# A change to a kernel

A Trainium2 kernel in raw Bass. Each change is traced through the code before it is run; then its result is given, and at the end why.

## The inputs

From the reference program:

~~~python
kernel_name = 'mk_cond_seq_d4_seqx_r4_4fd675'
~~~

The reference program's inputs, by name, type and shape:

~~~text
x: float32 [8, 256, 288]
cond_1152: float32 [8, 288]
L0_cond_P: float32 [288, 64]
L0_cond_W: float32 [2016, 288]
L0_cond_b: float32 [2016]
L1_cond_W_qkv: float32 [288, 864]
L1_cond_b_qkv: float32 [864]
L1_cond_W_proj: float32 [288, 288]
L1_cond_b_proj: float32 [288]
L1_cond_W_fc1: float32 [288, 1152]
L1_cond_b_fc1: float32 [1152]
L1_cond_W_fc2: float32 [1152, 288]
L1_cond_b_fc2: float32 [288]
L1_cond_W_ada: float32 [288, 1728]
L1_cond_b_ada: float32 [1728]
L2_cond_qkv_w: float32 [288, 864]
L2_cond_qkv_b: float32 [864]
L2_cond_out_w: float32 [288, 288]
L2_cond_out_b: float32 [288]
L2_cond_w1: float32 [288, 1152]
L2_cond_b1: float32 [1152]
L2_cond_w2: float32 [1152, 288]
L2_cond_b2: float32 [288]
L2_cond_ada_w: float32 [288, 1728]
L2_cond_ada_b: float32 [1728]
L3_cond_w_adaln: float32 [288, 1728]
L3_cond_b_adaln: float32 [1728]
L3_cond_w_qkv: float32 [288, 864]
L3_cond_b_qkv: float32 [864]
L3_cond_w_proj: float32 [288, 288]
L3_cond_b_proj: float32 [288]
L3_cond_w_gate: float32 [288, 4]
L3_cond_w1: float32 [4, 288, 1152]
L3_cond_b1: float32 [4, 1152]
L3_cond_w2: float32 [4, 1152, 288]
L3_cond_b2: float32 [4, 288]
~~~

## The kernel

This version passes the check below. Parts that the changes do not touch are left out, as marked.

~~~python
from contextlib import ExitStack
import concourse.bass as bass
from concourse import mybir
F32 = mybir.dt.float32
F32R = mybir.dt.float32r
I32 = mybir.dt.int32
ALU = mybir.AluOpType
ACT = mybir.ActivationFunctionType
AX = mybir.AxisListType
B, T, C = 8, 256, 288
P = 128
KC = 96
KT = C // KC
H, HD, HP = 16, 18, 32
G = H * HP // P
HJ = P // HP
LT = T // P
NEXT_AT = 10
PSLOTS = 3
F = 4 * C
FT = F // P
E = 4
LAYERS = 3
D = 64
NSK = D * (D - 1) // 2
CB = 2
CHUNKS = B // CB
CT = CB * LT
CN = CB * T
LN_EPS = 1e-6
SCALE = float(HD) ** -0.5
ONE = HD
WTILE, WROWS = 16, NSK // 16
TAYLOR = 14
EXP_NORM = 2.0
SQUARINGS = 17
QR_ALONE = 8
QR_SERIES = TAYLOR // 2
QR_SQUARED = D // 2 - QR_ALONE - QR_SERIES
assert QR_SQUARED == SQUARINGS
QR_C1, QR_C2 = 2 * QR_ALONE, 2 * (QR_ALONE + QR_SERIES)
RSQRT_SEED = 1597463007.0
MODS = 6 * C
SCRATCH_E = FT * C + KT * F
def build(nc, a):
    ctx = ExitStack()
    with ctx:
        def sb(name, shape, dt=F32):
            return ctx.enter_context(nc.sbuf_tensor(name, shape, dt))
        def sem(name):
            return ctx.enter_context(nc.semaphore(name))
        x_sb = sb("x_sb", [P, B * LT, C])
        wexp = sb("wexp", [P, E * SCRATCH_E])
        wq = sb("wq", [KC, KT, H, HP])
        wk = sb("wk", [KC, KT, H, HP])
        wv = sb("wv", [KC + 1, KT, C])
        wp = sb("wp", [KC + 1, KT, C])
        work = sb("work", [P, FT * CN])
        q_r = sb("q_r", [P, G, T], F32R)
        k_r = sb("k_r", [P, G, T], F32R)
        q_lo = sb("q_lo", [P, G, T], F32R)
        kz = sb("kz", [P, HJ, T], F32R)
        kz_lo = sb("kz_lo", [P, HJ, T], F32R)
        v_sb = sb("v_sb", [P, LT, H, HP])
        nmax = sb("nmax", [P, LT, H, HP])
        o_tok = sb("o_tok", [P, LT, C])
        o_t = sb("o_t", [KC + 1, KT, T])
# ... lines 68 to 87 left out
        q_t = work[:, 0:G * T].rearrange("p (g t) -> p g t", g=G)
        k_t = work[:, G * T:2 * G * T].rearrange("p (g t) -> p g t", g=G)
        p_t = work[:, 2 * G * T:2 * G * T + PSLOTS * LT * T].rearrange("p (r m t) -> p r m t", r=PSLOTS, m=LT)
        o_at = 2 * G * T + PSLOTS * LT * T
# ... lines 92 to 97 left out
        def early(parts, n):
            v = wexp[0:parts, pos[0]:pos[0] + n]
            pos[0] += n
            assert pos[0] <= E * SCRATCH_E
            return v
# ... lines 103 to 107 left out
        def early2(parts, n, at=[0]):
            v = work[0:parts, at[0]:at[0] + n]
            at[0] += n
            return v
        def square8(v):
            return v.rearrange("p a c -> p (a c)")[:, 0:B * D]
        cond_sb = early2(B, C)
        silu_sb = early2(B, C)
        mods_sb = early2(B, MODS)
        at_q = early2(D, C)
        p_nat = early2(KC, KT * D).rearrange("p (k d) -> p k d", k=KT)
        v_nat = early2(KC, KT * D).rearrange("p (k d) -> p k d", k=KT)
        u_nat = early2(KC, KT * D).rearrange("p (k d) -> p k d", k=KT)
        u_t = early2(D, C)
        vt_q = early2(D, C)
        aup = square8(xn[0:D, 0:2, :])
        ant = square8(xn[0:D, 2:4, :])
        ex = square8(acc[0:D, 0:2, :])
        ex_t = square8(acc[0:D, 2:4, :])
        ident8 = early2(D, B * D)
        smask = early2(D, D)
        nsm = o_tok[0:D, :, :].rearrange("p l c -> p (l c)")
        nn, nnt, pmt, tv1, nscr, vd1 = [nsm[:, i * D:(i + 1) * D] for i in range(6)]
        sq_junk = h_t[0:D, 0, 0:C]
        dot_junk = h_t[0:D, 1, 0:C]
        l0_x = [h_t[0:KC, :, 0:T], o_t[0:KC, :, :]]
        l0_z = [h_t[0:D, 0, T:2 * T], nsm[:, 0:T]]
        l0_zr = [h_t[0:D, 1, T:2 * T], nsm[:, T:2 * T]]
        rmi = [h_t[0:D, 2, T:T + P], gate[0:D, 0, 0:P]]
        q_small = [sc_small[:, i:i + 1] for i in range(26)]
        (esel, piv, rcol, sdot, sn, sng, y0, sgnh, nb2, pivh, dd, vpiv, uu, ww, nbv, ddv, kcol, krec, dg, rd, ry, rdd, zero, unused, tiny, rcolh) = q_small[:26]
        e_small = gm[0:D, :, :, :].rearrange("p a b c -> p (a b c)")
        nrow, cur, cur2, esc, eflag = [e_small[:, i * B:(i + 1) * B] for i in range(5)]
        nmx8 = e_small[0:B, 40:41]
        nrep = e_small[0:B, 48:48 + D]
        emask = ctx.enter_context(nc.sbuf_tensor("emask", [D, B], I32))
        ps = ctx.enter_context(nc.psum_tensor("ps", [P, 8, 512], F32))
        mods_d = nc.dram_tensor("mods_scratch", (LAYERS, B, MODS), F32).ap()
        def hps(unit_k):
            return ps[0:KC, unit_k // 2, (unit_k % 2) * T:(unit_k % 2 + 1) * T]
        def l0_ps(u, k):
            return ps[0:KC, 6 * u + k // 2, (k % 2) * T:(k % 2 + 1) * T]
        max_bank = [(2, 4)[h % 2] if h < H // 2 else 2 + h % 4 for h in range(H)]
        max_before = [max([i for i in range(h) if max_bank[i] == max_bank[h]], default=None) for h in range(H)]
        names = """l_x l_p l_w0 l_b0 l_cond l_aw l_ab l_aup l_attnw l_bqk l_mlpw0 l_mlpw1 l_mlpw2 l_mlpw3 l_mlpw4 l_mlpw5 l_gate l_mods l_out l_wg
            m_tanh c_ident c_init c_fix d_chain
            e_silu e_sT e_sTo e_wT e_wTo e_v e_vo e_mod e_modo e_modT e_modTo
            q_pT q_vb q_sn q_sq q_at q_vT q_vTo q_g q_no q_n q_u q_uo q_rt q_rtd
            x_up x_ant x_nr x_nro x_h x_ho x_rT x_sq x_sqo
            z_in z_xT z_xTo z_z z_zo z_zr z_zro z_d z_x z_rm
            n_xn n_T n_h
            t_qk t_qe t_v t_ve t_mx t_mxd t_nm t_nma t_s t_exp t_pv t_pve t_o t_on t_oT t_oTe t_pr t_xd t_lo t_kz
            m_f1 m_gelu m_f2 m_upd m_lg m_lge m_lt m_cw""".split()
        s = {n: sem(n) for n in names}
        N_INIT = 13
        block = ctx.enter_context(nc.Block())
        L = [dict(ada="L1_cond_W_ada", adab="L1_cond_b_ada", qkv="L1_cond_W_qkv", qkvb="L1_cond_b_qkv",
                  proj="L1_cond_W_proj", projb="L1_cond_b_proj", w1="L1_cond_W_fc1", b1="L1_cond_b_fc1",
                  w2="L1_cond_W_fc2", b2="L1_cond_b_fc2"),
             dict(ada="L2_cond_ada_w", adab="L2_cond_ada_b", qkv="L2_cond_qkv_w", qkvb="L2_cond_qkv_b",
                  proj="L2_cond_out_w", projb="L2_cond_out_b", w1="L2_cond_w1", b1="L2_cond_b1",
                  w2="L2_cond_w2", b2="L2_cond_b2"),
             dict(ada="L3_cond_w_adaln", adab="L3_cond_b_adaln", qkv="L3_cond_w_qkv", qkvb="L3_cond_b_qkv",
                  proj="L3_cond_w_proj", projb="L3_cond_b_proj", w1="L3_cond_w1", b1="L3_cond_b1",
                  w2="L3_cond_w2", b2="L3_cond_b2")]
        experts = [[0], [1], [0, 1, 2, 3]]
        passes = [CHUNKS * sum(len(experts[i]) for i in range(l)) for l in range(LAYERS + 1)]
        units_a = [l * 2 * B for l in range(LAYERS)]
        units_m = [u + B for u in units_a]
        ATTN_DMAS = 2 * KT + 4
        MLP_DMAS = 4
        order_mlp = [(0, 0, 0), (1, 0, 1), (2, 2, 2), (2, 3, 3), (2, 0, 0), (2, 1, 1)]
        @block.sync
        def _(sp):
            sp.dma_start(cond_sb, a["cond_1152"]).then_inc(s["l_cond"], 16)
            sp.dma_start(p_nat, a["L0_cond_P"].rearrange("(k p) d -> p k d", p=KC)).then_inc(s["l_p"], 16)
            sp.dma_start(w0_nat, a["L0_cond_W"].rearrange("(t p) c -> p t c", p=WROWS)).then_inc(s["l_w0"], 16)
            sp.dma_start(bias_b, a["L0_cond_b"].partition_broadcast(B)).then_inc(s["l_b0"], 16)
            sp.dma_start(ada_w, a[L[0]["ada"]].rearrange("(k p) n -> p k n", p=KC)).then_inc(s["l_aw"], 16)
            sp.dma_start(x_sb[:, 0:B * LT, :], a["x"].rearrange("b (l p) c -> p (b l) c", p=P)).then_inc(s["l_x"], 16)
            def attention_weights(l):
                qkv = a[L[l]["qkv"]]
                for k in range(KT):
                    for which, w in ((0, wq), (1, wk)):
                        sp.dma_start(w[:, k, :, 0:HD],
                                     qkv[k * KC:(k + 1) * KC, which * C:(which + 1) * C].rearrange("p (h d) -> p h d", d=HD)
                                     ).then_inc(s["l_attnw"], 16)
                sp.dma_start(wv[0:KC, :, :], qkv[:, 2 * C:3 * C].rearrange("(k p) n -> p k n", p=KC)).then_inc(s["l_attnw"], 16)
                sp.dma_start(wv[KC:KC + 1, KT - 1, :], a[L[l]["qkvb"]][2 * C:3 * C].rearrange("(o n) -> o n", o=1)
                             ).then_inc(s["l_attnw"], 16)
                sp.dma_start(wp[0:KC, :, :], a[L[l]["proj"]].rearrange("(k p) n -> p k n", p=KC)).then_inc(s["l_attnw"], 16)
                sp.dma_start(wp[KC:KC + 1, KT - 1, :], a[L[l]["projb"]].rearrange("(o n) -> o n", o=1)
                             ).then_inc(s["l_attnw"], 16)
                for j in range(HJ):
                    for which in range(2):
                        src = a[L[l]["qkvb"]][which * C:(which + 1) * C].rearrange("(g j d) -> j d g", g=G, j=HJ)[j]
                        sp.dma_start(bqk[j * HP:j * HP + HD, which, :], src, allow_slow_non_contiguous=True
                                     ).then_inc(s["l_bqk"], 16)
            def mlp_weights(n):
                l, e, buf = order_mlp[n]
                w1, w2, b1, b2 = (a[L[l][n]] for n in ("w1", "w2", "b1", "b2"))
                if l == 2:
                    w1, w2, b1, b2 = w1[e], w2[e], b1[e], b2[e]
                sp.dma_start(w1_sb[buf], w1.rearrange("(k p) f -> p k f", p=KC)).then_inc(s[f"l_mlpw{n}"], 16)
                sp.dma_start(w2_sb[buf], w2.rearrange("(f p) c -> p f c", p=P)).then_inc(s[f"l_mlpw{n}"], 16)
                sp.dma_start(b1_sb[:, buf, :], b1.rearrange("(f p) -> p f", p=P), allow_slow_non_contiguous=True
                             ).then_inc(s[f"l_mlpw{n}"], 16)
                sp.dma_start(b2_sb[:, buf, :], b2.partition_broadcast(P)).then_inc(s[f"l_mlpw{n}"], 16)
# ... lines 216 to 240 left out
            for l in range(LAYERS):
                if l:
                    sp.wait_ge(s["m_upd"], passes[l] * CT + 2)
                with sp.Fori(0, B) as b:
                    t = b + l * B
                    sp.wait_ge(s["t_xd"], t * LT + 1)
                    sp.dma_start(gate[:, 0, :], mods_d[l, b, 2 * C:3 * C].partition_broadcast(P)).then_inc(s["l_gate"], 16)
                sp.wait_ge(s["t_xd"], (l + 1) * B * LT + 1)
                if l + 1 < LAYERS:
                    attention_weights(l + 1)
# ... lines 251 to 267 left out
        def _(pool):
# ... lines 269 to 273 left out
            pool.affine_select(out=smask, in_=smask, compare_op=ALU.is_gt, fill=0.0, base=0,
                               pattern=[[1, D]], channel_multiplier=-1).then_inc(s["c_init"], 1)
            pool.memset(kz[:].bitcast(F32), 0.0).then_inc(s["c_init"], 1)
            pool.memset(kz_lo[:].bitcast(F32), 0.0).then_inc(s["c_init"], 1)
            pool.memset(wq[:], 0.0).then_inc(s["c_init"], 1)
            pool.memset(wk[:], 0.0).then_inc(s["c_init"], 1)
# ... lines 280 to 287 left out
        def _(act):
# ... lines 289 to 291 left out
            for n in range(12):
                act.wait_ge(s["e_wT"], n + 1)
                act.activation(w0_t[:, n // 4, (n % 4) * 4 * WROWS:(n % 4 + 1) * 4 * WROWS],
                               ps[0:KC, 1 + n % 4, 0:4 * WROWS], ACT.Copy).then_inc(s["e_wTo"], 1)
            for turns, c0 in ((QR_ALONE, 0), (QR_SERIES, QR_C1), (QR_SQUARED, QR_C2)):
                with act.Fori(0, turns) as m:
# ... lines 298 to 305 left out
            act.activation(ddv, ddv, ACT.Sqrt).then_inc(s["q_rtd"], 1)
            with act.Fori(0, B // 2) as pair:
                for u in range(2):
                    act.wait_ge(s["z_xT"], pair * 2 + u + 1)
                    for k in range(KT):
                        last = act.activation(l0_x[u][:, k, :], l0_ps(u, k), ACT.Copy)
                    last.then_inc(s["z_xTo"], 1)
                for u in range(2):
                    act.wait_ge(s["z_z"], pair * 2 + u + 1)
                    act.activation(l0_z[u], ps[0:D, 2 + u, 0:T], ACT.Copy).then_inc(s["z_zo"], 1)
                for u in range(2):
                    act.wait_ge(s["z_zr"], pair * 2 + u + 1)
                    act.activation(l0_zr[u], ps[0:D, 4 + u, 0:T], ACT.Copy).then_inc(s["z_zro"], 1)
            def modulate(l, phase, unit, idx, cb):
                act.wait_ge(s["n_T"], unit + 1)
                for k in range(KT):
                    last = act.activation(h_t[0:KC, k, cb * T:(cb + 1) * T], hps(k), ACT.Identity,
                                          bias=mod_t[:, l, 2 * phase, k, bass.ds(idx, 1)],
                                          scale=mod_t[:, l, 2 * phase + 1, k, bass.ds(idx, 1)])
                last.then_inc(s["n_h"], 1)
            for l in range(LAYERS):
                if l == 0:
                    act.wait_ge(s["e_modTo"], 2 * LAYERS)
                    act.wait_ge(s["l_mods"], 16 * LAYERS)
                act.wait_ge(s["l_bqk"], 16 * 2 * HJ * (l + 1))
                if l == 0:
                    modulate(l, 0, units_a[l], 0, 0)
                def output_transposed(t):
                    act.wait_ge(s["t_oT"], t + 1)
                    for k in range(KT):
                        last = act.activation(o_t[0:KC, k, :], hps(k), ACT.Copy)
                    last.then_inc(s["t_oTe"], 1)
                def turn(b, first=False, last_turn=False):
                    t = b + l * B
                    for half in range(2):
                        for which, tile, rounded in ((0, q_t, q_r[:]), (1, k_t, k_r[:])):
                            act.wait_ge(s["t_qk"], t * 4 + half * 2 + which + 1)
                            for g in (2 * half, 2 * half + 1):
                                for to in (rounded, tile):
                                    last = act.activation(to[:, g, :], ps[:, 2 + 2 * which + half, (g % 2) * T:(g % 2 + 1) * T],
                                                          ACT.Identity, bias=bqk[:, which, g:g + 1], scale=1.0)
                            last.then_inc(s["t_qe"], 1)
                            if half == 1 and which == 0 and not first:
                                output_transposed(t - 1)
                    for lt in range(LT):
                        act.wait_ge(s["t_v"], t * LT + lt + 1)
                        act.activation(v_sb[:, lt, :, 0:HD], ps[:, 6 + lt, 0:C].rearrange("p (h d) -> p h d", h=H), ACT.Copy
                                       ).then_inc(s["t_ve"], 1)
                    for h in range(H):
                        act.wait_ge(s["t_s"], t * H + h + 1)
                        if h >= PSLOTS:
                            act.wait_ge(s["t_pv"], t * H + h - PSLOTS + 1)
                        act.activation(p_t[:, h % PSLOTS, :, :], ps[:, 2 + h % HJ, :].rearrange("p (m t) -> p m t", m=LT),
                                       ACT.Exp, scale=SCALE).then_inc(s["t_exp"], 1)
                        if h == NEXT_AT + 1 and not last_turn:
                            modulate(l, 0, b + units_a[l] + 1, b + 1, 0)
                        for i in range(CB):
                            if h == NEXT_AT + 1 + 3 * i and last_turn:
                                modulate(l, 1, units_m[l] + i, i, i)
                        if h == H // 2 + 3:
                            act.wait_ge(s["t_pv"], t * H + H // 2)
                            act.activation(o_pad[:, 0:2, :].rearrange("p g t -> p (g t)"), ps[:, 6, :], ACT.Copy
                                           ).then_inc(s["t_pve"], 1)
                    act.wait_ge(s["t_pv"], t * H + H)
                    act.activation(o_pad[:, 2:4, :].rearrange("p g t -> p (g t)"), ps[:, 7, :], ACT.Copy
                                   ).then_inc(s["t_pve"], 1)
                turn(0, first=True)
                with act.Fori(1, B - 1) as b:
                    turn(b)
                turn(B - 1, last_turn=True)
                output_transposed((l + 1) * B - 1)
                ne = len(experts[l])
                for n in mlp_loads[l]:
                    act.wait_ge(s[f"l_mlpw{n}"], 16 * MLP_DMAS)
                def chunk(c, last_chunk=False):
                    if l == 2:
                        act.wait_ge(s["m_lg"], c + 1)
                        act.activation(lg4, ps[0:E, 7, :], ACT.Copy).then_inc(s["m_lge"], 1)
                        act.wait_ge(s["m_cw"], c + 1)
                        act.activation(gm[:, 5, :, 0], gm[:, 4, :, 0], ACT.Tanh, scale=0.5).then_inc(s["m_tanh"], 1)
                    for ei, e in enumerate(experts[l]):
                        n = c * ne + passes[l] + ei
                        for m in range(FT):
                            act.wait_ge(s["m_f1"], n * FT + m + 1)
                            act.activation(mid[:, m, :], ps[:, 2 + m % 3, :], ACT.Gelu_apprx_tanh,
                                           bias=b1_sb[:, e, m:m + 1], scale=1.0).then_inc(s["m_gelu"], 1)
                    if not last_chunk:
                        for i in range(CB):
                            modulate(l, 1, c * CB + units_m[l] + CB + i, c * CB + CB + i, i)
                    elif l + 1 < LAYERS:
                        modulate(l + 1, 0, units_a[l + 1], 0, 0)
                with act.Fori(0, CHUNKS - 1) as c:
                    chunk(c)
                chunk(CHUNKS - 1, last_chunk=True)
        @block.vector
        def _(dve):
            V = nc.vector
            chain = {"base": 0, "n": 0}
            def link(ins):
                chain["n"] += 1
                ins.then_inc(s["d_chain"], 1)
                dve.wait_ge(s["d_chain"], chain["base"] + chain["n"])
            class Turns:
                def __init__(self, n, per):
                    self.n, self.per = n, per
                def __enter__(self):
                    self.start = chain["base"] + chain["n"]
                    self.loop = dve.Fori(0, self.n)
                    i = self.loop.__enter__()
                    chain["base"], chain["n"] = i * self.per + self.start, 0
                    return i
                def __exit__(self, *e):
                    if e[0] is None:
                        assert chain["n"] == self.per, (chain["n"], self.per)
                    r = self.loop.__exit__(*e)
                    chain["base"], chain["n"] = self.start + self.n * self.per, 0
                    return r
            dve.wait_ge(s["c_init"], N_INIT)
            V.memset(v_sb[:, :, :, HD:HD + 1], 1.0).then_inc(s["c_fix"], 1)
            V.memset(tiny, 1e-36).then_inc(s["c_fix"], 1)
            link(V.tensor_reduce(kone[:], ident[:, ONE::HP], AX.X, ALU.add))
            V.tensor_scalar(bqk[:, 1, :], bqk[:, 1, :], kone[:, 0:1], None, ALU.add).then_inc(s["c_fix"], 1)
            V.memset(o_t[KC:KC + 1, :, :], 1.0).then_inc(s["c_fix"], 1)
# ... lines 429 to 432 left out
            last.then_inc(s["c_fix"], 1)
            dve.sem_inc(s["t_xd"], 1)
            dve.sem_inc(s["m_upd"], 2)
            dve.wait_ge(s["e_sT"], 1)
# ... lines 437 to 485 left out
            QR_LINKS = 2 * 8
# ... lines 487 to 491 left out
            dve.wait_ge(s["x_up"], 1)
            link(V.tensor_tensor(ant, ps[0:D, 3, :], aup, ALU.subtract))
            V.tensor_reduce(nrow, ant.rearrange("p (b d) -> p b d", b=B), AX.X, ALU.add, apply_absolute_value=True
                            ).then_inc(s["x_ant"], 1)
# ... lines 496 to 521 left out
            def square(i):
                dve.wait_ge(s["x_sqo"], i + 1)
                link(V.tensor_scalar(emask[:], cur2, EXP_NORM, None, ALU.is_gt))
                mask = emask[:].unsqueeze(2).broadcast_to((D, B, D))
                dve.wait_ge(s["x_sq"], i * 2 + 2)
                halved = V.tensor_scalar(cur2, cur2, 0.5, None, ALU.mult)
                V.copy_predicated(ex.rearrange("p (b d) -> p b d", b=B), mask,
                                  ps[0:D, 3, :].rearrange("p (b d) -> p b d", b=B))
                V.copy_predicated(ex_t.rearrange("p (b d) -> p b d", b=B), mask,
                                  ps[0:D, 4, :].rearrange("p (b d) -> p b d", b=B)).then_inc(s["x_sqo"], 1)
                link(halved)
# ... lines 533 to 536 left out
            dve.wait_ge(s["x_sqo"], SQUARINGS + 1)
            link(V.tensor_tensor(ex, ex, ident8, ALU.subtract))
            link(V.scalar_tensor_tensor(vt_q[:, 0:D], ident[0:D, 0:D], nbv, vt_q[:, 0:D], ALU.mult, ALU.add))
            V.reciprocal(ddv, ddv).then_inc(s["q_rt"], 1)
# ... lines 541 to 553 left out
            link(V.tensor_copy(nnt, ps[0:D, 1, 0:D]))
            V.tensor_tensor(pmt, ident[0:D, 0:D], nnt, ALU.subtract).then_inc(s["q_no"], 1)
            for r in range(5):
                dve.wait_ge(s["q_n"], 2 + 2 * r)
# ... lines 558 to 569 left out
            def l0_in(pair):
                for u in range(2):
                    b = pair * 2 + u
                    V.tensor_copy(xn[:, u * LT:(u + 1) * LT, :], x_sb[:, bass.ds(b * LT, LT), :]).then_inc(s["z_in"], 1)
                for u in range(2):
                    V.tensor_copy(rmi[u][:, 0:D], ex[:, bass.ds((pair * 2 + u) * D, D)])
                    V.tensor_copy(rmi[u][:, D:P], ex[:, bass.ds((pair * 2 + u) * D, D)]).then_inc(s["z_rm"], 1)
# ... lines 577 to 585 left out
            def layer_norm(tile, n, unit):
# ... lines 587 to 589 left out
                link(ins)
                link(V.tensor_tensor(dm, st[:, 0:n, 1], st[:, 0:n, 4], ALU.subtract))
                link(V.tensor_tensor(m2, st[:, 0:n, 1], st[:, 0:n, 4], ALU.add))
                link(V.tensor_tensor(q, st[:, 0:n, 2], st[:, 0:n, 5], ALU.add))
# ... lines 594 to 598 left out
                    link(V.tensor_tensor(y2, y, y, ALU.mult))
                    link(V.scalar_tensor_tensor(z, v, -0.5, y2, ALU.mult, ALU.mult))
                    link(V.scalar_tensor_tensor(y, z, 1.5, y, ALU.add, ALU.mult))
                link(V.scalar_tensor_tensor(nmr, m2, -0.5, y, ALU.mult, ALU.mult))
                for i in range(n):
                    ins = V.tensor_scalar(xn[:, i, :], x_sb[:, bass.ds(tile + i, 1), :].rearrange("p o c -> p (o c)"),
                                          y[:, i:i + 1], nmr[:, i:i + 1], ALU.mult, ALU.add)
                    if i % LT == LT - 1:
                        ins.then_inc(s["n_xn"], 1)
            LN_LINKS = 18
            for l in range(LAYERS):
                if l == 0:
                    layer_norm(0, LT, units_a[l])
                def normalise(t):
                    for lt in range(LT):
                        dve.wait_ge(s["t_o"], t * LT + lt + 1)
                        op = ps[:, 6 + lt, :].rearrange("p (h e) -> p h e", h=H)
                        link(V.reciprocal(rcp[:, lt, :], op[:, :, ONE]))
                        V.tensor_tensor(o_tok[:, lt, :].rearrange("p (h d) -> p h d", h=H), op[:, :, 0:HD],
                                        rcp[:, lt, :].unsqueeze(2).broadcast_to((P, H, HD)), ALU.mult
                                        ).then_inc(s["t_on"], 1)
                def update(b):
                    t = b + l * B
                    dve.wait_ge(s["l_gate"], (b + l * (B + B)) * 16 + 16)
                    for lt in range(LT):
                        dve.wait_ge(s["t_pr"], t * LT + lt + 1)
                        xt = x_sb[:, bass.ds(b * LT + lt, 1), :].rearrange("p o c -> p (o c)")
                        dve.wait_ge(s["t_xd"], t * LT + lt + 1)
                        link(V.tensor_tensor(upd, ps[:, lt, 0:C], gate[:, 0, :], ALU.mult))
                        V.tensor_tensor(xt, xt, upd, ALU.add).then_inc(s["t_xd"], 1)
                def turn(b, first=False, last_turn=False):
                    t = b + l * B
                    dve.wait_ge(s["n_T"], b + units_a[l] + 1)
                    if last_turn:
                        dve.wait_ge(s["t_xd"], (l * B + CB) * LT + 1)
                        layer_norm(0, CT, units_m[l])
                    else:
                        layer_norm((b + 1) * LT, LT, b + units_a[l] + 1)
                    if not first:
                        normalise(t - 1)
                    def add_maxima(i):
                        dve.wait_ge(s["t_nm"], t * 2 + i + 1)
                        qq = q_r[:, 2 * i:2 * i + 2, :].rearrange("p g t -> p (g t)")
                        V.tensor_tensor(qq, ps[:, 6 + i, :], qq, ALU.add).then_inc(s["t_nma"], 1)
                    def query_rests(half):
                        dve.wait_ge(s["t_qe"], t * 4 + half * 2 + 2)
                        gg = slice(2 * half, 2 * half + 2)
                        V.tensor_tensor(q_lo[:, gg, :], q_t[:, gg, :], q_r[:, gg, :], ALU.subtract).then_inc(s["t_lo"], 1)
                    def spread(*heads):
                        for h in heads:
                            g, j = h // HJ, h % HJ
                            r = slice(j * HP, (j + 1) * HP)
                            if h >= HJ:
                                dve.wait_ge(s["t_s"], t * H + h - HJ + 1)
                            V.tensor_copy(kz[r, j, :], k_r[r, g, :])
                            V.tensor_tensor(kz_lo[r, j, :], k_t[r, g, :], k_r[r, g, :], ALU.subtract).then_inc(s["t_kz"], 1)
                    for h in range(H):
                        dve.wait_ge(s["t_mx"], t * H + h + 1)
                        V.tensor_reduce(nmax[:, :, h, ONE], ps[:, max_bank[h], :].rearrange("p (l t) -> p l t", l=LT),
                                        AX.X, ALU.max, negate=True).then_inc(s["t_mxd"], 1)
                        if h == 7:
                            query_rests(0)
                            spread(0, 1)
                        if h == 11:
                            query_rests(1)
                            spread(2, 3)
                        if h == H - 3:
                            add_maxima(0)
                    add_maxima(1)
                    spread(4, 5, 6, 7)
                    if not first:
                        update(b - 1)
                    spread(*range(8, H))
                turn(0, first=True)
                with Turns(B - 2, LN_LINKS + 2 + 2) as i:
                    turn(i + 1)
                turn(B - 1, last_turn=True)
                normalise((l + 1) * B - 1)
                update(B - 1)
                dve.wait_ge(s["t_xd"], (l + 1) * B * LT + 1)
                ne = len(experts[l])
                def chunk(c, last_chunk=False):
                    dve.wait_ge(s["n_T"], c * CB + units_m[l] + CB)
                    if not last_chunk:
                        layer_norm((c + 1) * CT, CT, c * CB + units_m[l] + CB)
                    elif l + 1 < LAYERS:
                        dve.wait_ge(s["m_upd"], passes[l] * CT + CT + 2)
                        layer_norm(0, LT, units_a[l + 1])
                    if l == 2:
                        expert_gates = True
                        dve.wait_ge(s["m_lt"], c + 1)
                        lgt = gm[:, 0, :, :]
                        rank, s1, s2, tmp, m1, m2_ = gm[:, 1, :, :], gm[:, 2, :, :], gm[:, 3, :, :], gm[:, 6, :, :], gm[:, 7, :, 0], gm[:, 8, :, 0]
                        link(V.tensor_copy(lgt, ps[:, 7, 0:CT * E].rearrange("p (i e) -> p i e", i=CT)))
                        for j in range(E):
                            for lo, hi, op in ((0, j, ALU.is_gt), (j + 1, E, ALU.is_ge)):
                                if lo < hi:
                                    lj = lgt[:, :, j:j + 1].broadcast_to((P, CT, hi - lo))
                                    ins = V.tensor_tensor(cmp_[:, :, j, lo:hi], lj, lgt[:, :, lo:hi], op)
                        link(ins)
                        link(V.tensor_reduce(rank, cmp_[:].rearrange("p t j i -> p t i j"), AX.X, ALU.add))
                        link(V.tensor_scalar(s1, rank, 0.0, None, ALU.is_equal))
                        link(V.tensor_scalar(s2, rank, 1.0, None, ALU.is_equal))
                        link(V.tensor_tensor(tmp, s1, s2, ALU.subtract))
                        link(V.tensor_tensor(tmp, tmp, lgt, ALU.mult))
                        V.tensor_reduce(gm[:, 4, :, 0:1], tmp, AX.X, ALU.add).then_inc(s["m_cw"], 1)
                        dve.wait_ge(s["m_tanh"], c + 1)
                        link(V.tensor_tensor(tmp, s1, s2, ALU.subtract))
                        link(V.tensor_tensor(tmp, tmp, gm[:, 5, :, 0:1].broadcast_to((P, CT, E)), ALU.mult))
                        link(V.tensor_tensor(tmp, tmp, s1, ALU.add))
                        link(V.tensor_tensor(tmp, tmp, s2, ALU.add))
                        link(V.tensor_scalar(tmp, tmp, 0.5, None, ALU.mult))
                    if l == 2:
                        dve.wait_ge(s["z_x"], c * CT + B * LT)
                    dve.wait_ge(s["l_gate"], (c * CB + l * 2 * B + B + CB) * 16)
                    for ei, e in enumerate(experts[l]):
                        n = c * ne + passes[l] + ei
                        for m in mlp_loads[l] if ei == 0 else ():
                            dve.wait_ge(s[f"l_mlpw{m}"], 16 * MLP_DMAS)
                        for i in range(CT):
                            dve.wait_ge(s["m_f2"], n * CT + i + 1)
# ... lines 720 to 747 left out
        def _(pe):
# ... lines 749 to 789 left out
            def qr_step(j, half, c0=0):
                pe.wait_ge(s["q_at"], j + 2)
                pe.matmul(ps[:, 6 + half, c0:C], esel.broadcast_to((D, P)), at_q[:, c0:C], start=True, stop=True).then_inc(s["q_vb"], 1)
# ... lines 793 to 804 left out
            with pe.Fori(0, QR_SERIES) as i:
                for half in range(2):
# ... lines 807 to 809 left out
                    for b in range(1, B):
                        bb = slice(b * D, (b + 1) * D)
                        last = pe.matmul(ps[0:D, 3, bb], ant[:, bb], ex[:, bb], start=True, stop=True)
                    last.then_inc(s["x_h"], 1)
# ... lines 814 to 819 left out
            def square(i):
                pe.wait_ge(s["x_sqo"], i + 1)
                pe.matmul(ps[:, 3, 0:D], ex_t[:, 0:P], ex[:, 0:D], start=True, stop=True)
                for b in range(1, B):
                    bb = slice(b * D, (b + 1) * D)
                    last = pe.matmul(ps[0:D, 3, bb], ex_t[:, bb], ex[:, bb], start=True, stop=True)
                last.then_inc(s["x_sq"], 1)
            def square_t():
                for b in range(B):
                    bb = slice(b * D, (b + 1) * D)
                    last = pe.matmul(ps[0:D, 4, bb], ex[:, bb], ex_t[:, bb], start=True, stop=True)
                last.then_inc(s["x_sq"], 1)
# ... lines 832 to 884 left out
            def transposes(unit, cb):
                pe.wait_ge(s["n_xn"], unit + 1)
                for k in range(KT):
                    for lt in range(LT):
                        last = pe.transpose(ps[0:KC, k // 2, (k % 2) * T + lt * P:(k % 2) * T + (lt + 1) * P],
                                            xn[:, cb * LT + lt, k * KC:(k + 1) * KC], ident[:])
                last.then_inc(s["n_T"], 1)
            for l in range(LAYERS):
# ... lines 893 to 897 left out
                def output(t):
                    pe.wait_ge(s["t_pve"], t * 2 + 2)
                    for lt in range(LT):
                        for g in range(G):
                            last = pe.transpose(ps[:, 6 + lt, g * P:(g + 1) * P], o_pad[:, g, lt * P:(lt + 1) * P], ident[:])
                        last.then_inc(s["t_o"], 1)
                def output_transpose(t):
                    pe.wait_ge(s["t_on"], t * LT + LT)
                    for k in range(KT):
                        for lt in range(LT):
                            last = pe.transpose(ps[0:KC, k // 2, (k % 2) * T + lt * P:(k % 2) * T + (lt + 1) * P],
                                                o_tok[:, lt, k * KC:(k + 1) * KC], ident[:])
                    last.then_inc(s["t_oT"], 1)
                def project(t, lt):
                    pe.wait_ge(s["t_oTe"], t + 1)
                    for k in range(KT):
                        kk = KC + (k == KT - 1)
                        last = pe.matmul(ps[:, lt, 0:C], o_t[0:kk, k, lt * P:(lt + 1) * P], wp[0:kk, k, :],
                                         start=(k == 0), stop=(k == KT - 1))
                    last.then_inc(s["t_pr"], 1)
                def turn(b, first=False, last_turn=False):
                    t = b + l * B
                    def qk(which, g):
                        for k in range(KT):
                            last = pe.matmul(ps[:, 2 + 2 * which + g // 2, (g % 2) * T:(g % 2 + 1) * T],
                                             (wq, wk)[which][:, k, g * HJ:(g + 1) * HJ, :].rearrange("p h d -> p (h d)"),
                                             h_t[0:KC, k, 0:T], start=(k == 0), stop=(k == KT - 1))
                        if g % 2 == 1:
                            last.then_inc(s["t_qk"], 1)
                    def v(lt):
                        for k in range(KT):
                            kk = KC + (k == KT - 1)
                            last = pe.matmul(ps[:, 6 + lt, 0:C], h_t[0:kk, k, lt * P:(lt + 1) * P], wv[0:kk, k, :],
                                             start=(k == 0), stop=(k == KT - 1))
                        last.then_inc(s["t_v"], 1)
                    def scores(*heads):
                        for h in heads:
                            g, r = h // HJ, slice(h % HJ * HP, (h % HJ + 1) * HP)
                            if h == 0 or h == H // 2:
                                pe.wait_ge(s["t_qe"], t * 4 + (2 if h == 0 else 4))
                            if max_before[h] is not None:
                                pe.wait_ge(s["t_mxd"], t * H + max_before[h] + 1)
                            for lt in range(LT):
                                last = pe.matmul(ps[:, max_bank[h], lt * T:(lt + 1) * T], q_r[r, g, lt * P:(lt + 1) * P],
                                                 k_r[r, g, :], start=True, stop=True)
                            last.then_inc(s["t_mx"], 1)
                    def maxima(i):
                        pe.wait_ge(s["t_mxd"], t * H + (i + 1) * H // 2)
                        pe.wait_ge(s["t_ve"], t * LT + i + 1)
                        for g in (2 * i, 2 * i + 1):
                            for lt in range(LT):
                                last = pe.transpose(ps[:, 6 + i, (g % 2) * T + lt * P:(g % 2) * T + (lt + 1) * P],
                                                    nmax[:, lt, g * HJ:(g + 1) * HJ, :].rearrange("p h e -> p (h e)"), ident[:])
                        last.then_inc(s["t_nm"], 1)
                    pe.wait_ge(s["n_h"], b + units_a[l] + 1)
                    qk(0, 0)
                    qk(0, 1)
                    if not first:
                        output(t - 1)
                    qk(1, 0)
                    qk(1, 1)
                    qk(0, 2)
                    scores(0)
                    qk(0, 3)
                    scores(1)
                    if not first:
                        output_transpose(t - 1)
                    qk(1, 2)
                    scores(2, 3)
                    qk(1, 3)
                    scores(4, 5)
                    v(0)
                    scores(6, 7)
                    v(1)
                    scores(8, 9, 10, 11)
                    if not first:
                        project(t - 1, 0)
                    scores(12, 13)
                    maxima(0)
                    if not first:
                        project(t - 1, 1)
                    scores(14, 15)
                    def values(h):
                        g, r = h // HJ, slice(h % HJ * HP, (h % HJ + 1) * HP)
                        pe.wait_ge(s["t_exp"], t * H + h + 1)
                        for m in range(LT):
                            last = pe.matmul(ps[r, 6 + g // 2, (g % 2) * T:(g % 2 + 1) * T], v_sb[:, m, h, :],
                                             p_t[:, h % PSLOTS, m, :], start=(m == 0), stop=(m == LT - 1))
                        last.then_inc(s["t_pv"], 1)
                    for h in range(H):
                        g, j = h // HJ, h % HJ
                        if h % 8 == 0:
                            pe.wait_ge(s["t_nma"], t * 2 + h // 8 + 1)
                        if h >= HJ:
                            pe.wait_ge(s["t_exp"], t * H + h - HJ + 1)
                        else:
                            pe.wait_ge(s["t_mxd"], t * H + H - HJ + h + 1)
                        if h % 8 == 0:
                            pe.wait_ge(s["t_lo"], t * 2 + h // 8 + 1)
                        pe.wait_ge(s["t_kz"], t * H + h + 1)
                        for m in range(LT):
                            for i, (kk, qq) in enumerate(((kz, q_r), (kz, q_lo), (kz_lo, q_r))):
                                last = pe.matmul(ps[:, 2 + j, m * T:(m + 1) * T], kk[:, j, m * P:(m + 1) * P],
                                                 qq[:, g, :], start=(i == 0), stop=(i == 2))
                        last.then_inc(s["t_s"], 1)
                        if h == 1:
                            maxima(1)
                        if h >= 2:
                            values(h - 2)
                        if h == NEXT_AT:
                            pe.wait_ge(s["t_xd"], t * LT + 1)
                            transposes(units_m[l] if last_turn else b + units_a[l] + 1, 0)
                        if h == NEXT_AT + 3 and last_turn:
                            pe.wait_ge(s["n_h"], units_m[l] + 1)
                            transposes(units_m[l] + 1, 1)
                    values(H - 2)
                    values(H - 1)
                turn(0, first=True)
                with pe.Fori(1, B - 1) as b:
                    turn(b)
                turn(B - 1, last_turn=True)
                output((l + 1) * B - 1)
                pe.wait_ge(s["n_h"], units_m[l] + CB)
                output_transpose((l + 1) * B - 1)
                for lt in range(LT):
                    project((l + 1) * B - 1, lt)
                ne = len(experts[l])
                pe.wait_ge(s["t_xd"], (l + 1) * B * LT + 1)
                for n in mlp_loads[l]:
                    pe.wait_ge(s[f"l_mlpw{n}"], 16 * MLP_DMAS)
                if l == 2:
                    pe.wait_ge(s["l_wg"], 16)
                def chunk(c, last_chunk=False):
                    pe.wait_ge(s["n_h"], c * CB + units_m[l] + CB)
                    if l == 2:
                        for k in range(KT):
                            last = pe.matmul(ps[0:E, 7, :], wg_sb[:, k, :], h_t[0:KC, k, :], start=(k == 0), stop=(k == KT - 1))
                        last.then_inc(s["m_lg"], 1)
                        pe.wait_ge(s["m_lge"], c + 1)
                        for i in range(CT):
                            last = pe.matmul(ps[:, 7, i * E:(i + 1) * E], lg4[:, i * P:(i + 1) * P], ident[0:E, 0:E],
                                             start=True, stop=True)
                        last.then_inc(s["m_lt"], 1)
                    for ei, e in enumerate(experts[l]):
                        n = c * ne + passes[l] + ei
                        for m in range(FT):
                            if m >= 3:
                                pe.wait_ge(s["m_gelu"], n * FT + m - 2)
                            for k in range(KT):
# ... lines 1047 to 1064 left out
GATE_LINKS = 12
_INS = ['x', 'cond_1152', 'L0_cond_P', 'L0_cond_W', 'L0_cond_b', 'L1_cond_W_qkv', 'L1_cond_b_qkv', 'L1_cond_W_proj',
# ... lines 1067 to 1071 left out
_OUTS = [((B, T, C), 'float32')]
def kernel(**inputs):
# ... lines 1074 to 1079 left out
    for name in _INS:
        a = _np.ascontiguousarray(inputs[name])
        arrays[f"in_{name}_dram"] = a
        args[name] = nc.dram_tensor(f"in_{name}_dram", a.shape, _mybir.dt.from_np(a.dtype), kind="ExternalInput").ap()
    for i, (shape, dtype) in enumerate(_OUTS):
        dt = _mybir.dt.from_np(_np.dtype(dtype))
        args["out"] = nc.dram_tensor(f"out_{i}_dram", shape, dt, kind="ExternalOutput").ap()
# ... lines 1087 to 1091 left out
~~~

## The check

Each version is built for the chip and then run in the instruction-level simulator with its race detector on. The run must end, and the outputs must be finite and agree with the reference within bounds. A version can fail by a data race, a semaphore race, a deadlock, NaN or inf, wrong values, a read of memory that it has not written, or a refusal by the build. The simulator fills memory that was never written with NaN and refuses most reads of bytes that still belong to an earlier tile.

## Change 1, to the kernel above

~~~diff
--- before.py
+++ after.py
@@ -156,7 +156,7 @@
             x_up x_ant x_nr x_nro x_h x_ho x_rT x_sq x_sqo
             z_in z_xT z_xTo z_z z_zo z_zr z_zro z_d z_x z_rm
             n_xn n_T n_h
-            t_qk t_qe t_v t_ve t_mx t_mxd t_nm t_nma t_s t_exp t_pv t_pve t_o t_on t_oT t_oTe t_pr t_xd t_lo t_kz
+            t_qk t_qe t_v t_ve t_mx t_mxd t_nm t_nma t_s t_exp t_pv t_pve t_o t_on t_oT t_oTe t_pr t_xd t_lo t_kz t_kzl
             m_f1 m_gelu m_f2 m_upd m_lg m_lge m_lt m_cw""".split()
         s = {n: sem(n) for n in names}
         N_INIT = 13
@@ -351,12 +351,20 @@
                         act.wait_ge(s["t_v"], t * LT + lt + 1)
                         act.activation(v_sb[:, lt, :, 0:HD], ps[:, 6 + lt, 0:C].rearrange("p (h d) -> p h d", h=H), ACT.Copy
                                        ).then_inc(s["t_ve"], 1)
+                    def spread(h):
+                        g, j = h // HJ, h % HJ
+                        r = slice(j * HP, (j + 1) * HP)
+                        act.activation(kz[r, j, :], k_r[r, g, :], ACT.Copy).then_inc(s["t_kz"], 1)
+                    for h in range(HJ):
+                        spread(h)
                     for h in range(H):
                         act.wait_ge(s["t_s"], t * H + h + 1)
                         if h >= PSLOTS:
                             act.wait_ge(s["t_pv"], t * H + h - PSLOTS + 1)
                         act.activation(p_t[:, h % PSLOTS, :, :], ps[:, 2 + h % HJ, :].rearrange("p (m t) -> p m t", m=LT),
                                        ACT.Exp, scale=SCALE).then_inc(s["t_exp"], 1)
+                        if h + HJ < H:
+                            spread(h + HJ)
                         if h == NEXT_AT + 1 and not last_turn:
                             modulate(l, 0, b + units_a[l] + 1, b + 1, 0)
                         for i in range(CB):
@@ -644,31 +652,30 @@
                         dve.wait_ge(s["t_qe"], t * 4 + half * 2 + 2)
                         gg = slice(2 * half, 2 * half + 2)
                         V.tensor_tensor(q_lo[:, gg, :], q_t[:, gg, :], q_r[:, gg, :], ALU.subtract).then_inc(s["t_lo"], 1)
-                    def spread(*heads):
+                    def key_rests(*heads):
                         for h in heads:
                             g, j = h // HJ, h % HJ
                             r = slice(j * HP, (j + 1) * HP)
                             if h >= HJ:
                                 dve.wait_ge(s["t_s"], t * H + h - HJ + 1)
-                            V.tensor_copy(kz[r, j, :], k_r[r, g, :])
-                            V.tensor_tensor(kz_lo[r, j, :], k_t[r, g, :], k_r[r, g, :], ALU.subtract).then_inc(s["t_kz"], 1)
+                            V.tensor_tensor(kz_lo[r, j, :], k_t[r, g, :], k_r[r, g, :], ALU.subtract).then_inc(s["t_kzl"], 1)
                     for h in range(H):
                         dve.wait_ge(s["t_mx"], t * H + h + 1)
                         V.tensor_reduce(nmax[:, :, h, ONE], ps[:, max_bank[h], :].rearrange("p (l t) -> p l t", l=LT),
                                         AX.X, ALU.max, negate=True).then_inc(s["t_mxd"], 1)
-                        if h == 7:
+                        if h == 1:
                             query_rests(0)
-                            spread(0, 1)
-                        if h == 11:
-                            query_rests(1)
-                            spread(2, 3)
+                        if h in (3, 5):
+                            key_rests(h - 3, h - 2)
                         if h == H - 3:
                             add_maxima(0)
                     add_maxima(1)
-                    spread(4, 5, 6, 7)
+                    key_rests(4, 5)
+                    query_rests(1)
+                    key_rests(6, 7)
                     if not first:
                         update(b - 1)
-                    spread(*range(8, H))
+                    key_rests(*range(8, H))
                 turn(0, first=True)
                 with Turns(B - 2, LN_LINKS + 2 + 2) as i:
                     turn(i + 1)
@@ -995,6 +1002,7 @@
                         if h % 8 == 0:
                             pe.wait_ge(s["t_lo"], t * 2 + h // 8 + 1)
                         pe.wait_ge(s["t_kz"], t * H + h + 1)
+                        pe.wait_ge(s["t_kzl"], t * H + h + 1)
                         for m in range(LT):
                             for i, (kk, qq) in enumerate(((kz, q_r), (kz, q_lo), (kz_lo, q_r))):
                                 last = pe.matmul(ps[:, 2 + j, m * T:(m + 1) * T], kk[:, j, m * P:(m + 1) * P],
~~~

### Trace

1. The diff, in order.
 - Names: adds semaphore `t_kzl`.
 - ACT `turn`: new `spread(h)` copies `k_r[r, g, :]` to `kz[r, j, :]` and increments `t_kz`. Four calls come before the exp loop, then one after each exp for heads 4 to 15.
 - DVE `turn`: `spread` becomes `key_rests`, which writes only `kz_lo` and increments `t_kzl`. `query_rests(0)` moves from h == 7 to h == 1. `key_rests(0,1)` sits at h == 3 and `(2,3)` at h == 5. `query_rests(1)` moves from h == 11 to after `add_maxima(1)` and `key_rests(4, 5)`.
 - PE: adds `pe.wait_ge(s["t_kzl"], t * H + h + 1)` before each head's score group.

2. Are the counts of `t_kz` and `t_kzl` right? ACT posts `t_kz` for heads 0..3, then for 4..15 (h = 0..11), so 16 per turn in head order. DVE posts `t_kzl` for 0,1; 2,3; 4,5; 6,7; 8..15, also 16 in order. PE waits t*16+h+1 on each: 1 for head 0 and 16 for head 15 of turn 0, 17 for head 0 of turn 1. Each semaphore has one incrementing engine. The counts hold.

3. Does ACT read `k_r` before its own write has landed? `k_r[:, 0, :]` and `k_r[:, 1, :]` are written in half 0. Before `spread(0)` ACT waits `t_v` up to t*2+2. PE issues `v(0)` and `v(1)` after `scores(0)`, which waits `t_qe` for t*4+2, the count posted when K half 0 is done. The Trainium skill states that matmuls start and complete in program order, so `t_v` carries that completion back to ACT. Heads 8..15 read half 1: `spread(8)` follows ACT's wait for `t_s` at t*16+5, after PE has passed `scores(8)` with `t_qe` at t*4+4. Every such read is ordered.

4. Can ACT overwrite `kz` while PE reads it? `spread(4)` rewrites slot j = 0 after ACT waits `t_s` for t*16+1, when head 0's matmuls are finished. `spread(15)` rewrites j = 3 after the wait for t*16+12, so head 11 is finished. On the next turn `spread(0)` follows the previous turn's wait for head 15. The zero rows come from Pool's memsets. DVE waits `c_init` first, and its `n_xn` reaches ACT through PE's `n_T`. The copy is fp32r SBUF to fp32r SBUF at partitions 0, 32, 64 or 96, which ScalarE can access.

5. Are the earlier DVE reads ready? At h == 1, `query_rests(0)` waits `t_qe` at t*4+2, covering `q_t`, `q_r`, `k_t` and `k_r` of half 0. `key_rests(0..7)` use g = 0 and 1, so that wait suffices. `key_rests(8..15)` follow `query_rests(1)`, which waits t*4+4. For reuse of `q_lo` and early `kz_lo`, the `t_mx` wait in turn t means PE has finished the preceding turn's scores. Later `kz_lo` writes keep the `t_s` wait.

6. Can the new waits form a cycle? PE heads 0 to 3 need ACT's four copies, which need only `t_v`, and `key_rests(0..3)`, which need `t_mx`. Head 4 needs `spread(4)`, issued after exp 0, and `key_rests(4)`, which waits `t_s` for head 0. `add_maxima(1)` needs `maxima(1)`, which PE issues after head 1. `query_rests(1)` is reached once heads 0 and 1 are scored, before PE needs `t_lo` at t*2+2 for head 8. For exp 3, ACT needs values(0), issued after head 2. No cycle appears.

7. What does moving `query_rests(1)` past `add_maxima(1)` do to its operand? `add_maxima(1)` is `V.tensor_tensor(qq, ps[:, 6 + i, :], qq, ALU.add)` with `qq = q_r[:, 2:4, :]`. `query_rests(1)` is `V.tensor_tensor(q_lo[:, gg, :], q_t[:, gg, :], q_r[:, gg, :], ALU.subtract)` with `gg = slice(2, 4)`. It formerly ran at h == 11, before both additions. It now reads bytes that DVE itself has just written.

8. Does a wait order that read after that write? In turn 0 the sequence is:
 - `add_maxima(1)`: waits `t_nm` 2, writes `q_r[:, 2:4, :]`, increments `t_nma` to 2, with no `link`;
 - `key_rests(4)`: waits `t_s` 1;
 - `key_rests(5)`: waits `t_s` 2;
 - `query_rests(1)`: waits `t_qe` 4, then reads `q_r[:, 2:4, :]`.

 `t_qe` comes from ACT's projection evictions, long before. `t_s` 1 and 2 come from heads 0 and 1, for which PE waited `t_nma` only at 1, which is `add_maxima(0)`. The wait for `t_nma` 2 is at head 8. DVE itself never waits `t_nma`. Thus nothing carries the completion of `add_maxima(1)` to the read. Turn 1 repeats this with `t_nma` 4 against `t_s` 17 and 18.

9. Do the two intervening `key_rests` operations close it? The Trainium skill says that the drain does not make a same-engine read after write safe and that one intervening DVE operation removed the stale read in its measurement. That is an observation of timing, not a semaphore order. This kernel orders DVE's own dependencies with `link`, and makes DVE wait its own `t_xd` before the last turn's `layer_norm(0, CT, units_m[l])` although many operations lie between. The detector therefore has an unordered SBUF write and read on VectorE.

10. What would the values be if the read saw the finished sum? `nmax` places the negated maximum in lane `ONE`, and K has one added in that lane through `bqk`. `q_lo` in that lane becomes `q_t` minus a `q_r` holding the negative maximum, so it holds about plus the maximum. The product of `kz` with `q_lo` then cancels the subtraction for heads 8 to 15. Softmax is unchanged by such a shift unless exp overflows or its sum underflows, so this alone need not give wrong values. If the read saw old bytes, the result would be the original rest.

11. Other neighbours: `add_maxima(0)` still follows `query_rests(0)` (h == 1 against h == 13), and it waits `t_nm` from `maxima(0)`, for which PE waited `t_mxd` at t*16+8, posted after `query_rests(0)`, so half 0 is sound. `q_t` stays unmodified until the next turn, since PE passes `t_lo` first. Left-out lines do not lie between `add_maxima(1)` and `query_rests(1)`.

12. Weighing: the semaphore counts, the ACT copies and the `kz` reuse all close. The unordered DVE write and read of `q_r[:, 2:4, :]` is present on every schedule from the first turn. Loss of max subtraction comes second and may be harmless numerically. The forecast is a data race on `q_r`; the remaining doubt is whether the two intervening operations count as order for the detector.

Verdict before the run: it fails with a data race (chance of passing: 10 in 100).

### Result

The version failed with a data race.

~~~text
RaceCondition: Single-core race (core 0)
READ(q_r) without proper synchronization with prior op WRITE(q_r) which is DVE instruction #1765, but this READ is only synchronized with DVE instructions through #1764.
Prior Instruction I-3226 : DVE TensorTensor wait:S[t_nm]>=2 out=[dt.float32r@q_r_set+512:[[1024, 128], [1, 512]]] in=[dt.float32@ps_set+3584:[[4096, 128], [1, 512]], dt.float32r@q_r_set+512:[[1024, 128], [1, 512]]] op=AluOpType.add  update:S[t_nma]++1
Current Instruction I-3232 : DVE TensorTensor wait:S[t_qe]>=4 out=[dt.float32r@q_lo_set+512:[[1024, 128], [1, 512]]] in=[dt.float32@work_set+512:[[4608, 128], [1, 512]], dt.float32r@q_r_set+512:[[1024, 128], [1, 512]]] op=AluOpType.subtract  update:S[t_lo]++1
~~~

## Trying a fix

Step 8 found this fault. The write I-3226, DVE #1765, waiting `t_nm` 2, is `add_maxima(1)`; the read I-3232, waiting `t_qe` 4, is `query_rests(1)`, synchronized only through #1764. The rest needs the values before the addition, so its place is the reduction loop.

~~~diff
--- before.py
+++ after.py
@@ -668,9 +668,10 @@
                         if h in (3, 5):
                             key_rests(h - 3, h - 2)
+                        if h == 11:
+                            query_rests(1)
                         if h == H - 3:
                             add_maxima(0)
                     add_maxima(1)
                     key_rests(4, 5)
-                    query_rests(1)
                     key_rests(6, 7)
                     if not first:
~~~

At h == 11 the read of `q_r` precedes the addition. `maxima(1)` waits `t_mxd` at t*16+16, posted later by DVE, and its `t_nm` returns that order to `add_maxima(1)`. The `t_qe` wait at t*4+4 still precedes `key_rests(8)`. `t_lo` keeps two posts per turn, and no link count changes. The remaining risk is a hidden fault in the new ACT copies of `kz`, whose traced orders hold. Chance of passing: 90 in 100.

The patched version passed the check.

The run confirms that the moved read was the fault and that the ACT copies, `t_kzl` and the early `key_rests` pass with it mended; the patched version was not run on a chip. The patch cures the fault. It gives up one line of the change, since `query_rests(1)` is back at `h == 11`. Half 0 needs no such mend: `query_rests(0)` at `h == 1` already precedes `add_maxima(0)`.

## Why change 1 failed

The deciding rule comes from the message and the Trainium skill's VectorE page: program order on that engine does not make a read after write safe. Before the change, `query_rests(1)` stood in the reduction loop, ahead of both additions, so it read only what ACT had written, under its `t_qe` wait.

For a chip the case is unclear. The same page reports that one intervening DVE operation removed the stale read, and two stand between here; that is a measurement, not an ordering. By the page's model, a VectorE instruction whose operands start in another quadrant than the last ones starts only when every earlier VectorE instruction has finished. `key_rests(5)` starts at partition 32, after operands that start at partition 0, so under that model the read would see the finished sum, which is the case of step 10.

The trace in hindsight. Steps 7 and 8 decided it, and they hold: the moved read follows DVE's own write of `q_r[:, 2:4, :]`, and no wait on that path carries the write's completion.

The first result settles step 12's doubt: two intervening operations do not count as order for the detector. The patched version's pass bears out the closing of the counts, the ACT copies and the `kz` reuse in steps 2 to 4 as far as the check reaches. Step 10's value analysis was not run.

To carry over. When a change moves a VectorE read past a VectorE write of the same bytes, look for a wait or an explicit drain that carries that write's completion to the read; for the check, other intervening instructions and waits on older counts do not supply it.
